# A change to a kernel

A Trainium2 kernel in raw Bass. Each change is traced through the code before it is run; then its result is given, and at the end why.

## The inputs

The reference program's inputs, by name, type and shape:

~~~text
L0_attn_hidden_states: float32 [4, 1024, 128]
L0_attn_W_in: float32 [512, 128]
L0_attn_W_out: float32 [128, 256]
L0_attn_conv_w_fwd: float32 [256, 4]
L0_attn_conv_b_fwd: float32 [256]
L0_attn_Wx_fwd: float32 [96, 256]
L0_attn_Wdt_fwd: float32 [256, 64]
L0_attn_bdt_fwd: float32 [256]
L0_attn_A_log_fwd: float32 [256, 16]
L0_attn_D_fwd: float32 [256]
L0_attn_conv_w_rev: float32 [256, 4]
L0_attn_conv_b_rev: float32 [256]
L0_attn_Wx_rev: float32 [96, 256]
L0_attn_Wdt_rev: float32 [256, 64]
L0_attn_bdt_rev: float32 [256]
L0_attn_A_log_rev: float32 [256, 16]
L0_attn_D_rev: float32 [256]
L0_ffn_weight: float32 [128, 128]
L0_ffn_ln_gamma: float32 [128]
L0_ffn_ln_beta: float32 [128]
~~~

## The kernel

This version passes the check below. Parts that the changes do not touch are left out, as marked.

~~~python
import concourse.bass as bass
from concourse import mybir
from contextlib import ExitStack
BATCH, SEQ, MODEL = 4, 1024, 128
INNER, STATES, TAPS, RANK = 256, 16, 4, 64
P = 128
DT = INNER // P
CHUNK = 512
CHUNKS = SEQ // CHUNK
TT = CHUNK // P
TILES = BATCH * SEQ // P
FWD, REV = 0, 1
GROUPS = ((FWD, 0), (FWD, 1), (REV, 1), (REV, 0))
NG = len(GROUPS)
RING = 4
QUAD, BLOCK = 4, 32
# ... lines 17 to 53 stand in the diff
    return NPC * b + sum(len(POOL_C[i]) for i in range(s)) + sum(m in POOL_C[s] for m in range(n))
def build(nc, h, w_in, w_out, conv_w_f, conv_b_f, wx_f, wdt_f, bdt_f, alog_f, d_f,
# ... lines 56 to 63 left out
    with ExitStack() as ctx:
        def sb(name, shape, dt=f32):
            return ctx.enter_context(nc.sbuf_tensor(name, shape, dt))
        def pb(name, shape):
            return ctx.enter_context(nc.psum_tensor(name, shape, f32))
        def sem(name):
            return ctx.enter_context(nc.semaphore(name))
        ident = sb("ident", [P, P])
        stack = sb("stack", [P, BLOCK])
        select = sb("select", [P, STATES // QUAD, P])
# ... lines 74 to 92 left out
        PAD = TAPS - 1
        h_t = sb("h_t", [P, PAD + SEQ + PAD])
        silu_z = sb("silu_z", [P, DT, SEQ])
        xs = sb("xs", [P, 2, DT, CHUNK])
        step = sb("step", [P, DT, 2, CHUNK])
        dt, dtx = step[:, :, 0, :], step[:, :, 1, :]
        x_dbl = sb("x_dbl", [P, 2, CHUNK])
# ... lines 100 to 115 stand in the diff
        spread_of = sb("spread_of", [P, 2, TT])
        neg_mean = sb("neg_mean", [P, TT])
        rstd = sb("rstd", [P, 2, TT])
# ... lines 119 to 125 stand in the diff
        w_in_raw = ch[:, 0, :, :].rearrange("p a t -> p (a t)")[:, 0:4 * P].rearrange("p (q m) -> p q m", q=4)
        w_out_raw = ch[:, 1, 0, 0:INNER]
        wx_raw = ch[:, 1, 1, :].rearrange("p (g e) -> p g e", g=2)
# ... lines 129 to 135 stand in the diff
        rstd_last = ch[:, 1, 0, 0:TILES]
# ... lines 137 to 142 stand in the diff
        c_ps = pb("c_ps", [P, 2, CHUNK])
        pre = pb("pre", [P, CHUNK])
        (w_in_in, conv_in, w_raw_in, weights_in, dt_cols_in, cols_in, ident_zero, ident_ready, pads_ready, raw_zero, half_ready, small_dve, select_ready, weights_ps,
         weights_sb, a_ps, a_log_ready, a_exp, a_ready, diag_ready, h_in_ready, h_res_ready, ht_ps, ht_sb, z_ps,
         z_raw, silu_z_ready, scaled_ready, w_conv_ps, w_conv_sb, conv_ps, conv_sb, xs_ready, x_dbl_ps, x_dbl_sb,
         u_ps, u_taken, dt_ready, dtx_ready, first_dt, first_dtx, conv_b_in, h_first_in,
         rows_stored, dbx_ready, da_ready, scanned, carried, c_ps_ready, ch_vector,
# ... lines 150 to 156 stand in the diff
             "u_ps u_taken dt_ready dtx_ready first_dt first_dtx conv_b_in h_first_in "
             "rows_stored dbx_ready da_ready scanned carried c_ps_ready ch_vector "
# ... lines 159 to 166 stand in the diff
            return (b, s + 1) if s + 1 < NG else (b + 1, 0)
        def before(b, s):
            return (b, s - 1) if s else (b - 1, NG - 1)
        def prepares(prepare, b, s, n, last):
            nxt = following(b, s)
# ... lines 172 to 187 left out
        def chunk_of(s):
            c = GROUPS[s][1]
            return slice(c * CHUNK, (c + 1) * CHUNK)
        def in_scan_order(ap, s):
            return ap if GROUPS[s][0] == FWD else ap[:, ::-1]
# ... lines 193 to 202 left out
        def _(sp):
# ... lines 204 to 235 left out
            def store_rows(b, s):
                sp.wait_ge(x_dbl_sb, NG * b + s + 1)
                sp.dma_start(bc_rows[s].rearrange("n c t -> c n t"), x_dbl[0:2 * STATES, s % 2, :]).then_inc(rows_stored, 16)
            def load_step(b, s, r):
                group = NG * b + s
                if group == 0 and r < 2:
                    sp.wait_ge(first_dtx, 1)
                else:
# ... lines 244 to 250 stand in the diff
                    sp.dma_start(step_rep[:, r, e].rearrange("p c t -> p (c t)"),
                                 rows.unsqueeze(1).to_broadcast([BLOCK, QUAD, 2 * CHUNK])).then_inc(step_in[r], 16)
            def load_bc(b, s, k):
# ... lines 254 to 264 stand in the diff
            def store_x1(b, h_e):
                e = 2 * b + h_e
                sp.wait_ge(x1_ready, TT * (e + 1))
                sp.dma_start(x1_rows[:, x1_tiles(e), :], xn[:]).then_inc(x1_stored, 16)
            def batch(b, first, last):
                for s in range(NG):
                    group = NG * b + s
                    nxt = following(b, s)
# ... lines 273 to 275 left out
                    if s == 0 and not last:
                        sp.wait_ge(ht_ps, CHUNKS * (b + 1))
                        sp.dma_start(h_in[:], tokens_of(b + 1)).then_inc(h_in_ready, 16)
                    if s == 2:
                        if not first:
                            sp.wait_ge(resid_ready, CHUNKS * b)
# ... lines 282 to 311 stand in the diff
                else:
                    sp.wait_ge(final_ready, c + 1)
                sp.dma_start(out_tiles[:, piece_tiles(c), :], z_last[:, piece_tiles(c), :]).then_inc(stored, 16)
            sp.wait_ge(stored, 16 * len(LAST_PIECES))
        @block.gpsimd
        def _(pool):
# ... lines 318 to 323 left out
            nc.gpsimd.memset(h_t[:, PAD + SEQ:], 0.0).then_inc(pads_ready, 1)
            nc.gpsimd.memset(half[:], -0.5).then_inc(half_ready, 1)
# ... lines 326 to 332 stand in the diff
                if not (group == 0 and n < RING):
                    pool.wait_ge(scanned, 2 * (UNITS * group + n - RING + 1))
                nc.gpsimd.tensor_tensor(dbx[:, n % RING], dtx_rep[:, r],
                                        b_rep[:, s % 2, k, :].unsqueeze(1).to_broadcast([P, 2, CHUNK]),
                                        ALU.mult).then_inc(dbx_ready, 1)
            def times_c(b, s, n):
                group, k = NG * b + s, quad_of(n)
                pool.wait_ge(bc_in[s % 2][k], 16 * (group // 2 + 1))
                pool.wait_ge(scanned, 2 * (UNITS * group + n + 1))
                if not (group == 0 and n < RING):
                    pool.wait_ge(summed, UNITS * group + n - RING + 1)
                nc.gpsimd.tensor_tensor(ch[:, n % RING], hs[:, n % RING],
                                        c_rep[:, s % 2, k, :].unsqueeze(1).to_broadcast([P, 2, CHUNK]),
                                        ALU.mult).then_inc(ch_pool, 1)
# ... lines 347 to 354 left out
            def both_norms(e):
# ... lines 356 to 367 left out
                nc.gpsimd.tensor_tensor(bias[:], rstd[:], neg_mean[:].unsqueeze(1).to_broadcast([P, 2, TT]),
                                        ALU.mult).then_inc(bias_ready, 1)
            def batch(b, first, last):
                for s in range(NG):
                    for n in range(UNITS):
# ... lines 373 to 379 stand in the diff
                            times_step(*following(b, s))
                        if s == NG - 1 or (s == 0 and not first):
# ... lines 382 to 410 left out
        def _(act):
            nc.scalar.preload_act_table_set(SILU)
            def copy_ht(b, c):
                act.wait_ge(ht_ps, CHUNKS * b + c + 1)
                bank = c_ps[:, c, :] if isinstance(b, int) and b == 0 else pre[:]
                nc.scalar.copy(h_t[:, PAD + c * CHUNK:PAD + (c + 1) * CHUNK], bank).then_inc(ht_sb, 1)
            def copy_w_conv(g, half):
                act.wait_ge(w_conv_ps, 2 * g + half + 1)
                bank = y_ps[:, half, :] if g == FWD else pre[:]
                nc.scalar.copy(w_conv[:, g, 2 * half:2 * half + 2, :].rearrange("p k e -> p (k e)"), bank).then_inc(w_conv_sb, 1)
# ... lines 421 to 427 stand in the diff
                q = NG * b + s
                g, c = GROUPS[s]
                par = s % 2
                zero = isinstance(q, int) and q == 0
                if stage in ("take conv0", "take conv1"):
# ... lines 433 to 437 left out
                    bank = c_ps[:, 0, :] if zero and a else pre[:]
# ... lines 439 to 442 left out
                if stage == "copy x_dbl":
                    act.wait_ge(x_dbl_ps, q + 1)
# ... lines 445 to 451 stand in the diff
                    act.wait_ge(u_ps, 2 * q + a + 1)
                    if not zero and a == 0:
                        act.wait_ge(dt_ready, q)
                    bank = c_ps[:, 1, :] if zero and a else pre[:]
                    nc.scalar.activation(u[:, a], bank, ACT.Identity, bias=bdt[:, g, a:a + 1]).then_inc(u_taken, 1)
                if stage == "softplus":
                    act.wait_ge(u_taken, 2 * (q + 1))
                    if q:
# ... lines 460 to 468 stand in the diff
                nc.scalar.activation(part, part, ACT.Silu).then_inc(silu_z_ready, 1)
            def keep_state(b, s, n):
                act.wait_ge(scanned, DT * (UNITS * (NG * b + s) + n + 1))
                nc.scalar.copy(carry[:, :, n:n + 1],
                               hs[:, n % RING, :, last_column(s):last_column(s) + 1]).then_inc(carried, 1)
            def normalise(b_e, h_e):
                e = 2 * b_e + h_e
# ... lines 476 to 481 stand in the diff
            def keep_x1(b_e, h_e):
                e = 2 * b_e + h_e
                if e:
                    act.wait_ge(x1_stored, 16 * e)
                for j in range(TT):
                    nc.scalar.activation(xn[:, j, :], resid[:, j, :], ACT.Identity, scale=rstd[:, 0, j:j + 1],
                                         bias=bias[:, 0, j:j + 1]).then_inc(x1_ready, 1)
            def norm_out(b_e, h_e):
# ... lines 490 to 496 stand in the diff
                for s in range(NG):
                    group = NG * b + s
# ... lines 499 to 501 left out
                    for n in range(UNITS):
                        first_half, last_half = 2 * n, 2 * n + 1
                        if n in (FIRST_STAGES["silu"], LATER_STAGES["softplus"]):
                            last_half += EXPS_AHEAD
                        if n - 1 in (FIRST_STAGES["silu"], LATER_STAGES["softplus"]):
# ... lines 507 to 521 stand in the diff
                        elif n < 2 and s in (1, 3):
                            keep_state(b, s - 1, n - 2 + UNITS)
# ... lines 524 to 529 stand in the diff
                            if n == PROJECTIONS_READ[f"z{j}"] and s == j // 2:
                                copy_z(b, j)
                        if s == 2 and not last:
# ... lines 533 to 535 left out
                        if s == NG - 1 or (s == 0 and not first):
                            of, h_e = (b, 0) if s else (b - 1, 1)
# ... lines 538 to 574 left out
            act.wait_ge(a_ready, 1)
# ... lines 576 to 581 stand in the diff
            act.wait_ge(x1_stored, 16 * (2 * BATCH - 1))
            for j in range(TT):
                nc.scalar.activation(xn[:, j, :], pre[:, j * P:(j + 1) * P], ACT.Identity, scale=rstd[:, 0, j:j + 1],
                                     bias=bias[:, 0, j:j + 1]).then_inc(x1_ready, 1)
            for c in range(len(LAST_PIECES) - 1):
                act.wait_ge(bias_last_ready, c + 1)
                for j in LAST_PIECES[c]:
                    for t in range(TT):
                        m = j * TT + t
                        ins = nc.scalar.activation(z_last[:, m, :], last_bank(j)[:, t * P:(t + 1) * P], ACT.Identity,
                                                   scale=rstd_last[:, m:m + 1], bias=bias_last[:, m:m + 1])
                ins.then_inc(final_ready, 1)
        @block.vector
        def _(dve):
# ... lines 596 to 647 left out
            def constants():
                dve.wait_ge(a_exp, 1)
                nc.vector.tensor_scalar(neg_a[:], neg_a[:], -1.0, None, ALU.mult).then_inc(a_ready, 1)
                for g in range(2):
                    for a in range(DT):
                        nc.vector.tensor_scalar(diag_d[:, g, a, :], ident[:], d_col[:, g, a:a + 1], None,
# ... lines 654 to 689 stand in the diff
                dve.wait_ge(h_res_ready, 16 * (b + 1))
                dve.wait_ge(o_ps, e + 1)
# ... lines 692 to 700 left out
            def mean(b, h_e):
# ... lines 702 to 705 left out
                for j in range(TT):
                    ins = nc.vector.bn_aggr(mv[:, j, :], stats[:, j, :])
                ins.then_inc(mv_ready, 1)
            def largest(b, h_e):
                e = 2 * b + h_e
# ... lines 711 to 717 stand in the diff
                    group = NG * b + s
                    g, c = GROUPS[s]
                    starts = s in (0, 2)
                    for n in range(UNITS):
# ... lines 722 to 729 stand in the diff
                                    wait_c_product(dve, *before(b, s), n - RING + UNITS)
                                if n >= RING and starts:
                                    dve.wait_ge(carried, UNITS * (2 * b + s // 2) + n - RING + 1)
                                elif n < RING and not starts:
                                    dve.wait_ge(carried, UNITS * (2 * b + s // 2) + n - RING + UNITS + 1)
                            if starts:
                                initial = 0.0
                            else:
                                initial = carry[:, e, n:n + 1]
# ... lines 739 to 746 stand in the diff
                            residual(*closing)
# ... lines 748 to 773 left out
            constants()
            dve.wait_ge(cols_in, 16 * 4)
            scale_w_in(REV)
            batches(dve, batch)
            times_c(BATCH - 1, NG - 1, UNITS - 1)
            gate_half(BATCH - 1, 1)
            dve.wait_ge(o_ps, 2 * BATCH)
            for j in range(TT):
                nc.vector.bn_stats(stats[:, j, :], pre[:, j * P:(j + 1) * P]).then_inc(stats_ready, 1)
            mean(BATCH - 1, 1)
            dve.wait_ge(mv_ready, 2 * BATCH)
            nc.vector.tensor_scalar(spread_of[:, 1, :], mv[:, :, 1], 1.0 + LN2_EPS, LN1_EPS * LN2_EPS,
                                    ALU.mult, ALU.add).then_inc(last_spread, 1)
# ... lines 787 to 793 left out
            gamma, inverse, scale_out, scale, limit, minus_limit = (tiny[:, k:k + 1] for k in range(5, 11))
# ... lines 795 to 801 left out
            nc.vector.tensor_scalar(scale_out, gamma, tiny[:, 2:3], 1.0 / QB, ALU.mult, ALU.mult).then_inc(small_dve, 1)
            nc.vector.tensor_scalar(limit, gamma, (QB - QUANT_EPS) / QB, None, ALU.mult).then_inc(small_dve, 1)
            small[0] += 3
# ... lines 805 to 810 stand in the diff
            nc.vector.tensor_scalar(w_q_scaled, w_q[:], scale, None, ALU.mult).then_inc(wq_scaled, 1)
            for j in LAST_ORDER[1:]:
                clip(j)
            def last_statistics(c):
# ... lines 815 to 821 left out
                for m in range(tiles.start, tiles.stop):
                    ins = nc.vector.bn_aggr(mv_last[:, m, :], stats_last[:, m, :])
# ... lines 824 to 845 left out
        def _(pe):
# ... lines 847 to 926 left out
            def replicate_a():
                pe.wait_ge(dt_cols_in, 16 * 6)
                for a in range(DT):
                    for j in range(QUAD):
                        at = (QUAD * a + j) * 2 * STATES
                        ins = nc.tensor.matmul(da_ps[:, 0, at:at + 2 * STATES], spread[:, j, :], a_log[:, :, a, :], start=True, stop=True)
                ins.then_inc(a_ps, 1)
            def make_u(b, s, a):
                q = NG * b + s
                bank = pre[:]
                if a == 0:
                    pe.wait_ge(x_dbl_sb, q + 1)
                elif isinstance(q, int) and q == 0:
                    bank = c_ps[:, 1, :]
                else:
                    pe.wait_ge(u_taken, 2 * q + 1)
                nc.tensor.matmul(bank, wdt_t[:, GROUPS[s][0], a, :], x_dbl[:, s % 2, :], start=True, stop=True).then_inc(u_ps, 1)
            def broadcast_c(b, s, n):
# ... lines 945 to 955 stand in the diff
                wait_c_product(pe, b, s, n + 1)
# ... lines 957 to 963 stand in the diff
                if s == 0 and first:
                    pe.wait_ge(weights_sb, 2)
                    pe.wait_ge(diag_ready, 4)
                elif s == 0:
                    pe.wait_ge(g_ready, CHUNKS * b)
# ... lines 969 to 976 left out
            def output_product(b, h_e, last):
# ... lines 978 to 981 left out
                elif h_e == 0:
                    pe.wait_ge(u_taken, 2 * (NG * (b + 1) + 1))
                elif last:
                    pe.wait_ge(xn_sb, e)
                else:
# ... lines 987 to 995 stand in the diff
                if isinstance(b, int) and b == BATCH - 1:
                    pe.wait_ge(resid_ready, e + 1)
                elif h_e == 0:
# ... lines 999 to 1001 left out
                for t in range(TT):
                    ins = nc.tensor.transpose(pre[:, t * P:(t + 1) * P], xhat[:, t, :], ident[:])
                ins.then_inc(xn_ps, 1)
            def batch(b, first, last):
                before_conv = ((z_raw, DT * CHUNKS * b + 2), (z_raw, DT * CHUNKS * (b + 1)),
                               (ht_sb, CHUNKS * (b + 2)), (resid_ready, 2 * b + 1))
# ... lines 1008 to 1015 stand in the diff
                                    make_u(*following(b, s), a)
                        for a in range(DT):
                            if n == CONVOLVE[s][a] and not (last and s >= NG - 2):
                                convolve(*following(*following(b, s)), a, before_conv[s])
                        if s == NG - 1 or (s == 0 and not first):
                            of, h_e = (b, 0) if s else (b - 1, 1)
# ... lines 1022 to 1025 left out
                        if first and s == 0 and n in TRANSPOSE_REV:
                            half = TRANSPOSE_REV.index(n)
# ... lines 1028 to 1038 left out
                        if n == 1 and NG * b + s:
                            add_units(*before(b, s), UNITS - 2)
                        if n == CLOSING["start sum"]:
# ... lines 1042 to 1047 stand in the diff
            warm_up(10)
            transpose_h(0, 0)
# ... lines 1050 to 1061 left out
            replicate_a()
            pe.wait_ge(weights_sb, 4)
# ... lines 1064 to 1069 stand in the diff
                    pe.wait_ge(h_res_ready, 16 * BATCH)
                    pe.wait_ge(xn_sb, 2 * BATCH - 1)
                    nc.tensor.matmul(pre[:], ident[:], h_res[:, 0:TT, :].rearrange("p t m -> p (t m)"), start=True, stop=False)
                    pe.wait_ge(g_half, 1)
# ... lines 1074 to 1080 stand in the diff
            def start_last(j):
                if j == LAST_PIECES[-1][0]:
# ... lines 1083 to 1089 stand in the diff
            last_output_half(1)
            pe.wait_ge(ch_vector, NVC * BATCH)
            pe.wait_ge(scanned, 2 * UNITS * NG * BATCH)
# ... lines 1093 to 1095 left out
            for t in range(TT):
                ins = nc.tensor.transpose(da_ps[:, 2, t * P:(t + 1) * P], xhat[:, t, :], ident[:])
# ... lines 1098 to 1130 left out
~~~

## The check

Each version is built for the chip and then run in the instruction-level simulator with its race detector on. The run must end, and the outputs must be finite and agree with the reference within bounds. A version can fail by a data race, a semaphore race, a deadlock, NaN or inf, wrong values, a read of memory that it has not written, or a refusal by the build. The simulator fills memory that was never written with NaN and refuses most reads of bytes that still belong to an earlier tile.

## Change 1, to the kernel above

~~~diff
--- before.py
+++ after.py
@@ -17,37 +17,61 @@
 UNITS = STATES // QUAD * INNER // BLOCK // 2
 TRANSPOSE_REV, COPY_REV = (4, 5), (5, 6)
 FIRST_STAGES = {"silu": 14, "x_dbl": 15}
-LATER_STAGES = {"copy x_dbl": 0, "u0": 1, "u1": 2, "take u0": 2, "take u1": 4, "softplus": 5, "dtx": 6}
-CONVOLVE = ((9, 10), (8, 10), (9, 11), (6, 8))
-CONVOLVE_READ = ((10, 12), (9, 12), (10, 13), (7, 10))
-PROJECTIONS = {"z0": 5, "z1": 7, "z2": 4, "z3": 6, "h0": 4, "h1": 6}
-PROJECTIONS_READ = {"z0": 6, "z1": 8, "z2": 5, "z3": 7, "h0": 5, "h1": 8}
+LATER_STAGES = {"copy x_dbl": 0, "u0": 1, "u1": 2, "take u0": 2, "take u1": 3, "softplus": 5, "dtx": 6}
+CONVOLVE = ((7, 11), (7, 11), (7, 11), (7, 11))
+CONVOLVE_READ = ((9, 12), (9, 12), (9, 13), (9, 12))
+PROJECTIONS = {"z0": 5, "z1": 6, "z2": 4, "z3": 5, "h0": 4, "h1": 5}
+PROJECTIONS_READ = {"z0": 6, "z1": 7, "z2": 5, "z3": 6, "h0": 5, "h1": 6}
 CLOSING = {"save": 3, "start sum": 3, "gate": 2, "output": 4, "residual": 5, "mean": 6, "deviation": 6,
-           "scale": 8, "keep": 9, "transpose": 12, "affine": 14, "largest": 14}
+           "scale": 8, "keep": 9, "transpose": 13, "affine": 14, "largest": 15}
 EXPS_AHEAD = 1
 B_AHEAD = 3
 DA_BANKS = 3
-POOL_C = ((1, 4, 8, 11, 13),) * (NG - 1) + ((1, 4, 8, 11, 14),)
+STATE_QUADS = ((0, 1, 2, 3), (0, 3, 1, 2))
+TOKEN_QUAD = 3
+B_QUADS = STATES // QUAD - 1
+DA_SLOTS = 6
+TOKENS_TAKEN = (10, 15)
+TOKENS_SCALED = ((11, 12, 13, 14), (0, 1, 2, 3))
+FIRST_TOKENS_TAKEN = 2
+FIRST_TOKENS_SCALED = ((0, 1), (2, 3))
+POOL_C = ((1, 2, 3, 5, 9, 12, 13),) * NG
 NPC = sum(len(units) for units in POOL_C)
 NVC = NG * UNITS - NPC
-C_BANKS = 2
 LN1_EPS, LN2_EPS, QUANT_EPS, QB = 1e-5, 1e-3, 1e-5, 128.0
 ROUND = 1.5 * 2.0 ** 23
 EXP, SILU, SOFTPLUS = "exp_and_others", "silu_and_others", "softplus"
 def half_of(n):
     return n // (UNITS // DT)
+def place_of(n):
+    return n % (UNITS // DT) // 2
 def quad_of(n):
-    return n % (UNITS // DT) // 2
+    return STATE_QUADS[half_of(n)][place_of(n)]
+def by_token(n):
+    return quad_of(n) == TOKEN_QUAD
+TOKEN_UNITS = tuple(n for n in range(UNITS) if by_token(n))
+TOKEN_HALVES = 2 * len(TOKEN_UNITS)
+def token_half(group, n, e):
+    return TOKEN_HALVES * group + 2 * TOKEN_UNITS.index(n) + e
+def scan_of_token_half(j):
+    group, at = divmod(j, TOKEN_HALVES)
+    return 2 * UNITS * group + 2 * TOKEN_UNITS[at // 2] + at % 2
+def pool_b(b, s, n=0):
+    return (UNITS - len(TOKEN_UNITS)) * (NG * b + s) + sum(not by_token(m) for m in range(n))
 def slot_of(n):
     return 2 * half_of(n) + n % 2
 def column_block(n, e):
     return slice(BLOCK * (2 * (n % 2) + e), BLOCK * (2 * (n % 2) + e + 1))
 def last_of_slot(r):
     return (r // 2) * (UNITS // DT) + 6 + r % 2
-def last_of_quad(k):
-    return UNITS // DT + 2 * k + 1
 def vector_c(b, s, n=0):
     return NVC * b + sum(UNITS - len(POOL_C[i]) for i in range(s)) + sum(m not in POOL_C[s] for m in range(n))
+def for_vector(s, n):
+    return n not in POOL_C[s] or n ^ 1 not in POOL_C[s]
+def c_banks(b, s, n=0):
+    whole = sum(for_vector(i, m) for i in range(NG) for m in range(0, UNITS, 2))
+    return (whole * b + sum(for_vector(i, m) for i in range(s) for m in range(0, UNITS, 2))
+            + sum(for_vector(s, m) for m in range(0, n, 2)))
 def joined(s, n):
     return n not in POOL_C[s] and n ^ 1 not in POOL_C[s]
 def pool_c(b, s, n=0):
@@ -100,16 +124,18 @@
         u = sb("u", [P, DT, CHUNK])
         step_rep = sb("step_rep", [P, 2 * DT, 2, 2, CHUNK])
         dt_rep, dtx_rep = step_rep[:, :, :, 0, :], step_rep[:, :, :, 1, :]
-        bc_rep = sb("bc_rep", [P, 2, STATES // QUAD, 2, CHUNK])
+        bc_rep = sb("bc_rep", [P, 2, B_QUADS, 2, CHUNK])
         b_rep, c_rep = bc_rep[:, :, :, 0, :], bc_rep[:, :, :, 1, :]
         dbx = sb("dbx", [P, RING, DT, CHUNK])
         hs = sb("hs", [P, RING, DT, CHUNK])
         ch = sb("ch", [P, RING, DT, CHUNK])
         carry = sb("carry", [P, 2, UNITS])
         y_fwd = sb("y_fwd", [P, DT, CHUNK])
-        gated = sb("gated", [P, DT, CHUNK])
+        b_cols = sb("b_cols", [P, 2, TT, QUAD])
+        dbx_tok = sb("dbx_tok", [P, TT, INNER, QUAD])
+        da_sb = sb("da_sb", [P, DA_SLOTS, CHUNK])
         w_scaled = [y_fwd[:, :, :].rearrange("p a (k m) -> p (a k) m", m=P).rearrange("p (k a) m -> p k a m", a=DT),
-                    gated[:, :, :].rearrange("p a (k m) -> p (a k) m", m=P).rearrange("p (k a) m -> p k a m", a=DT)]
+                    silu_z[:, 1, :].rearrange("p (k a m) -> p k a m", a=DT, m=P)]
         resid = sb("resid", [P, TT, P])
         stats = sb("stats", [P, TT, 6])
         mv = sb("mv", [P, TT, 2])
@@ -119,7 +145,6 @@
         bias = sb("bias", [P, 2, TT])
         xhat = sb("xhat", [P, TT, P])
         xn = sb("xn", [P, TT, P])
-        xn_t = sb("xn_t", [P, TILES * P])
         part_max = sb("part_max", [P, TILES // TT])
         half = sb("half", [P, TILES])
         tiny = sb("tiny", [P, 16])
@@ -129,7 +154,10 @@
         wdt_raw = ch[:, 2, 0, :].rearrange("p (g a r) -> p g a r", g=2, a=DT)
         spread = resid[:]
         a_rows = xn[:, 0:2, :].rearrange("p t m -> p (t m)").rearrange("p (k i) -> p k i", i=QUAD)
+        xn_t = step_rep[:, 0:DT].rearrange("p r e c t -> p (r e c t)")
+        xhat_row = xhat[:, :, :].rearrange("p t m -> p (t m)")
         x1_last = bc_rep[:, 0].rearrange("p k c t -> p (k c t)").rearrange("p (j m) -> p j m", m=P)
+        x1_latest = y_fwd[:, 0, :].rearrange("p (t m) -> p t m", m=P)
         z_last = hs[:, :, :, :].rearrange("p a b t -> p (a b t)").rearrange("p (j m) -> p j m", m=P)
         stats_last = ch[:, 0, 0, 0:TILES * 6].rearrange("p (j s) -> p j s", s=6)
         mv_last = ch[:, 0, 1, 0:TILES * 2].rearrange("p (j s) -> p j s", s=2)
@@ -137,6 +165,7 @@
         bias_last = ch[:, 1, 1, 0:TILES]
         w_q_scaled = ch[:, 2, 0, 0:P]
         x1_rows = nc.dram_tensor("x1_rows", (P, TILES, P), f32).ap()
+        xn_rows = nc.dram_tensor("xn_rows", (P, (BATCH - 1) * SEQ), f32).ap()
         bc_rows = nc.dram_tensor("bc_rows", (NG, STATES, 2, CHUNK), f32).ap()
         y_ps = pb("y_ps", [P, DT, CHUNK])
         da_ps = pb("da_ps", [P, DA_BANKS, CHUNK])
@@ -150,7 +179,8 @@
          ch_pool, summed, y_saved, g_ready, o_ps, resid_ready, stats_ready, mv_ready,
          spread_ready, rstd_ready, bias_ready, x1_ready, x1_stored, x1_in, xn_ready, xn_ps, xn_sb, max_ready, all_max,
          w_sum, w_sum_all, wq_ready, wq_scaled, bias_last_ready, clipped, out_ps, mv_last_ready,
-         rstd_last_ready, final_ready, stored, g_half, last_spread, last_rstd, x1_sum, final_dve) = [sem(n) for n in (
+         rstd_last_ready, final_ready, stored, g_half, last_spread, last_rstd, x1_sum, final_dve,
+         dtx_t_ps, tokens_scaled, dbx_ps, xn_stored, xn_in) = [sem(n) for n in (
              "w_in_in conv_in w_raw_in weights_in dt_cols_in cols_in ident_zero ident_ready pads_ready raw_zero half_ready small_dve select_ready weights_ps "
              "weights_sb a_ps a_log_ready a_exp a_ready diag_ready h_in_ready h_res_ready ht_ps ht_sb z_ps "
              "z_raw silu_z_ready scaled_ready w_conv_ps w_conv_sb conv_ps conv_sb xs_ready x_dbl_ps x_dbl_sb "
@@ -159,8 +189,10 @@
              "ch_pool summed y_saved g_ready o_ps resid_ready stats_ready mv_ready "
              "spread_ready rstd_ready bias_ready x1_ready x1_stored x1_in xn_ready xn_ps xn_sb max_ready all_max "
              "w_sum w_sum_all wq_ready wq_scaled bias_last_ready clipped out_ps mv_last_ready "
-             "rstd_last_ready final_ready stored g_half last_spread last_rstd x1_sum final_dve").split()]
-        bc_in = [[sem(f"bc_in{half}_{k}") for k in range(STATES // QUAD)] for half in range(2)]
+             "rstd_last_ready final_ready stored g_half last_spread last_rstd x1_sum final_dve "
+             "dtx_t_ps tokens_scaled dbx_ps xn_stored xn_in").split()]
+        bc_in = [[sem(f"bc_in{half}_{k}") for k in range(B_QUADS)] for half in range(2)]
+        b_cols_in = [sem(f"b_cols_in{half}") for half in range(2)]
         step_in = [sem(f"step_in{r}") for r in range(2 * DT)]
         block = ctx.enter_context(nc.Block())
         def following(b, s):
@@ -244,7 +276,7 @@
                     sp.wait_ge(dtx_ready, group + 1)
                 if group:
                     sp.wait_ge(da_ready, 2 * (UNITS * (group - 1) + last_of_slot(r) + 1))
-                    sp.wait_ge(dbx_ready, UNITS * (group - 1) + last_of_slot(r) + 1)
+                    sp.wait_ge(dbx_ready, pool_b(*before(b, s), last_of_slot(r) + 1))
                 for e in range(2):
                     k = BLOCK * (2 * (r % 2) + e)
                     rows = step[k:k + BLOCK, r // 2].rearrange("p c t -> p (c t)")
@@ -254,11 +286,25 @@
                 group = NG * b + s
                 sp.wait_ge(rows_stored, 16 * (group + 1))
                 if group >= 2:
-                    sp.wait_ge(dbx_ready, UNITS * (group - 1))
+                    sp.wait_ge(dbx_ready, pool_b(*before(b, s)))
                     sp.wait_ge(ch_pool, pool_c(*before(b, s)))
                 rows = bc_rows[s, QUAD * k:QUAD * (k + 1)].rearrange("n c t -> n (c t)")
                 sp.dma_start(bc_rep[:, s % 2, k].rearrange("p c t -> p (c t)"),
                              rows.unsqueeze(0).to_broadcast([BLOCK, QUAD, 2 * CHUNK])).then_inc(bc_in[s % 2][k], 16)
+            def load_b_cols(b, s):
+                group = NG * b + s
+                sp.wait_ge(rows_stored, 16 * (group + 1))
+                if group >= 2:
+                    sp.wait_ge(tokens_scaled, TT * QUAD * (group - 1))
+                rows = bc_rows[s, QUAD * TOKEN_QUAD:QUAD * (TOKEN_QUAD + 1), 0, :]
+                for t in range(TT):
+                    sp.dma_start(b_cols[:, s % 2, t, :], rows[:, t * P:(t + 1) * P].rearrange("i p -> p i"),
+                                 allow_slow_non_contiguous=True).then_inc(b_cols_in[s % 2], 16)
+            def xn_columns(e):
+                return slice(SEQ * (e // 2) + (1 - e % 2) * CHUNK, SEQ * (e // 2) + (2 - e % 2) * CHUNK)
+            def store_xn(e):
+                sp.wait_ge(xn_sb, e + 1)
+                sp.dma_start(xn_rows[:, xn_columns(e)], xhat_row).then_inc(xn_stored, 16)
             def x1_tiles(e):
                 tile = TILES // BATCH * (e // 2) + (1 - e % 2) * TT
                 return slice(tile, tile + TT)
@@ -282,30 +328,41 @@
                         sp.dma_start(h_res[:], tokens_of(b)).then_inc(h_res_ready, 16)
                     if not (last and s == NG - 1):
                         store_rows(*nxt)
-                        for k in range(STATES // QUAD):
+                        for k in range(B_QUADS):
                             load_bc(*nxt, k)
+                        load_b_cols(*nxt)
                         load_step(*nxt, 0)
                         load_step(*nxt, 1)
                     if last and s == NG - 1:
-                        sp.wait_ge(dbx_ready, UNITS * group)
+                        sp.wait_ge(dbx_ready, pool_b(b, s))
                         sp.wait_ge(ch_pool, pool_c(b, s))
                         sp.wait_ge(x1_stored, 16 * (2 * BATCH - 2))
                         sp.dma_start(x1_last[:, 0:TILES - 2 * TT, :], x1_rows[:, 0:TILES - 2 * TT, :]).then_inc(x1_in, 16)
+                    if last and s == NG - 1:
+                        sp.wait_ge(dbx_ready, pool_b(b, s, UNITS // DT))
+                        sp.wait_ge(da_ready, 2 * UNITS * group + UNITS)
+                        sp.wait_ge(xn_stored, 16 * (2 * BATCH - 2))
+                        sp.dma_start(xn_t[:, 0:(BATCH - 1) * SEQ], xn_rows).then_inc(xn_in, 16)
                     if s == NG - 1:
                         store_x1(b, 0)
+                        if not last:
+                            store_xn(2 * b)
                     if s == 0 and not first:
                         store_x1(b - 1, 1)
+                        store_xn(2 * b - 1)
             store_rows(0, 0)
             load_bc(0, 0, 0)
             load_step(0, 0, 0)
             load_step(0, 0, 1)
-            for k in range(1, STATES // QUAD):
+            load_b_cols(0, 0)
+            for k in range(1, B_QUADS):
                 load_bc(0, 0, k)
             for r in (2, 3):
                 load_step(0, 0, r)
             batches(sp, batch)
             sp.wait_ge(x1_stored, 16 * (2 * BATCH - 1))
-            sp.dma_start(x1_last[:, TILES - TT:, :], x1_rows[:, TILES - TT:, :]).then_inc(x1_in, 16)
+            sp.wait_ge(summed, UNITS * (NG * BATCH - 1) + 1)
+            sp.dma_start(x1_latest, x1_rows[:, TILES - TT:, :]).then_inc(x1_in, 16)
             for c in range(len(LAST_PIECES)):
                 if c == len(LAST_PIECES) - 1:
                     sp.wait_ge(final_dve, 1)
@@ -326,7 +383,7 @@
             pool.wait_ge(half_ready, 1)
             def times_b(b, s, n):
                 group, r, k = NG * b + s, slot_of(n), quad_of(n)
-                if k == 0:
+                if place_of(n) == 0:
                     pool.wait_ge(step_in[r], 2 * 16 * (group + 1))
                 if half_of(n) == 0:
                     pool.wait_ge(bc_in[s % 2][k], 16 * (group // 2 + 1))
@@ -373,7 +430,8 @@
                         if n - 1 in POOL_C[s]:
                             times_c(b, s, n - 1)
                         if n + B_AHEAD < UNITS:
-                            times_b(b, s, n + B_AHEAD)
+                            if not by_token(n + B_AHEAD):
+                                times_b(b, s, n + B_AHEAD)
                         elif not (last and s == NG - 1):
                             times_b(*following(b, s), n + B_AHEAD - UNITS)
                         if n == LATER_STAGES["dtx"] and not (last and s == NG - 1):
@@ -421,7 +479,7 @@
             def copy_z(b, j):
                 a, c = divmod(j, CHUNKS)
                 if j == 0 and not (isinstance(b, int) and b == 0):
-                    act.wait_ge(g_ready, CHUNKS * b)
+                    act.wait_ge(o_ps, CHUNKS * b)
                 act.wait_ge(z_ps, DT * CHUNKS * b + j + 1)
                 nc.scalar.copy(silu_z[:, a, c * CHUNK:(c + 1) * CHUNK], pre[:]).then_inc(z_raw, 1)
             def prepare(b, s, stage):
@@ -445,7 +503,7 @@
                     if q >= 2:
                         act.wait_ge(u_ps, 2 * (q - 1))
                         act.wait_ge(rows_stored, 16 * (q - 1))
-                        act.wait_ge(c_ps_ready, UNITS // 2 * (q - 1))
+                        act.wait_ge(c_ps_ready, c_banks(*divmod(q - 1, NG)))
                     nc.scalar.copy(x_dbl[:, par, :], pre[:]).then_inc(x_dbl_sb, 1)
                 if stage in ("take u0", "take u1"):
                     a = int(stage[-1])
@@ -460,9 +518,21 @@
                         for k in range(2 * DT):
                             act.wait_ge(step_in[k], 2 * 16 * q)
                         act.wait_ge(dtx_ready, q)
+                        act.wait_ge(dtx_t_ps, 2 * q)
                     nc.scalar.preload_act_table_set(SOFTPLUS)
                     nc.scalar.activation(dt, u[:], ACT.Softplus).then_inc(dt_ready, 1)
                     nc.scalar.preload_act_table_set(EXP)
+            def scale_tokens(b, s, f, at, slots):
+                group = NG * b + s
+                act.wait_ge(dtx_t_ps, 2 * group + f + 1)
+                act.wait_ge(b_cols_in[s % 2], 16 * TT * (group // 2 + 1))
+                if group:
+                    act.wait_ge(dbx_ps, TOKEN_HALVES * group)
+                share = 2 * QUAD // slots
+                for m in range(share * at, share * (at + 1)):
+                    t, i = divmod(m, QUAD)
+                    nc.scalar.activation(dbx_tok[:, 2 * f + t, :, i], c_ps[:, 1, t * INNER:(t + 1) * INNER], ACT.Identity,
+                                         scale=b_cols[:, s % 2, 2 * f + t, i:i + 1]).then_inc(tokens_scaled, 1)
             def silu_of_z(b, c):
                 act.wait_ge(z_raw, DT * CHUNKS * (b + 1))
                 part = silu_z[:, :, c * CHUNK:(c + 1) * CHUNK]
@@ -476,6 +546,8 @@
                 act.wait_ge(bias_ready, e + 1)
                 if e:
                     act.wait_ge(xn_ps, e)
+                    act.wait_ge(max_ready, e)
+                    act.wait_ge(xn_stored, 16 * e)
                 for j in range(TT):
                     nc.scalar.activation(xhat[:, j, :], resid[:, j, :], ACT.Identity, scale=rstd[:, 1, j:j + 1],
                                          bias=bias[:, 1, j:j + 1]).then_inc(xn_ready, 1)
@@ -490,7 +562,10 @@
                 e = 2 * b_e + h_e
                 act.wait_ge(xn_ps, e + 1)
                 col = (SEQ * b_e + (1 - h_e) * CHUNK)
-                dst = xn_t[:, col:col + CHUNK] if isinstance(col, int) else xn_t[:, bass.ds(col, CHUNK)]
+                dst = xhat_row
+                if b_e == BATCH - 1:
+                    act.wait_ge(dbx_ready, pool_b(b_e, NG - 1, UNITS // DT))
+                    dst = xn_t[:, col:col + CHUNK]
                 nc.scalar.activation(dst, pre[:], ACT.Identity,
                                      scale=gamma_col[:], bias=beta_col[:]).then_inc(xn_sb, 1)
             def batch(b, first, last):
@@ -507,15 +582,21 @@
                             first_half += EXPS_AHEAD
                         for half in range(first_half, last_half + 1):
                             unit, e = divmod(half, 2)
-                            if half >= DA_BANKS:
+                            bank = da_ps[:, half % DA_BANKS, :]
+                            if by_token(unit):
+                                j = token_half(group, unit, e)
+                                bank = da_sb[:, j % DA_SLOTS, :]
+                                if j >= DA_SLOTS:
+                                    act.wait_ge(scanned, scan_of_token_half(j - DA_SLOTS) + 1)
+                            elif half >= DA_BANKS:
                                 act.wait_ge(scanned, 2 * UNITS * group + half - DA_BANKS + 1)
                             elif not (first and s == 0):
                                 same_bank = max(k for k in range(2 * UNITS) if k % DA_BANKS == half)
                                 act.wait_ge(scanned, 2 * UNITS * (group - 1) + same_bank + 1)
                             r, k = slot_of(unit), quad_of(unit)
-                            if k == 0 and e == 0:
+                            if place_of(unit) == 0 and e == 0:
                                 act.wait_ge(step_in[r], 2 * 16 * (group + 1))
-                            nc.scalar.activation(da_ps[:, half % DA_BANKS, :], dt_rep[:, r, e, :], ACT.Exp,
+                            nc.scalar.activation(bank, dt_rep[:, r, e, :], ACT.Exp,
                                                  scale=neg_a[:, half_of(unit), 2 * (unit % 2) + e, g, k:k + 1]).then_inc(da_ready, 1)
                         if n >= 2 and s in (0, 2):
                             keep_state(b, s, n - 2)
@@ -524,6 +605,13 @@
                         if n == CLOSING["save"] and s == 1:
                             act.wait_ge(summed, UNITS * group)
                             nc.scalar.copy(y_fwd[:], y_ps[:]).then_inc(y_saved, 1)
+                        for f in range(2):
+                            if group == 0 and n in FIRST_TOKENS_SCALED[f]:
+                                scale_tokens(b, s, f, FIRST_TOKENS_SCALED[f].index(n), len(FIRST_TOKENS_SCALED[f]))
+                        if group and n in TOKENS_SCALED[1]:
+                            scale_tokens(b, s, 1, TOKENS_SCALED[1].index(n), len(TOKENS_SCALED[1]))
+                        if n in TOKENS_SCALED[0] and not (last and s == NG - 1):
+                            scale_tokens(*following(b, s), 0, TOKENS_SCALED[0].index(n), len(TOKENS_SCALED[0]))
                         if first and s == 0 and n in COPY_REV:
                             copy_w_conv(REV, COPY_REV.index(n))
                         for j in range(DT * CHUNKS):
@@ -576,6 +664,7 @@
             act.wait_ge(cols_in, 16 * 4)
             batches(act, batch)
             act.wait_ge(xn_ps, 2 * BATCH)
+            act.wait_ge(dbx_ready, pool_b(BATCH, 0))
             nc.scalar.activation(xn_t[:, SEQ * (BATCH - 1):SEQ * (BATCH - 1) + CHUNK], da_ps[:, 2, :], ACT.Identity,
                                  scale=gamma_col[:], bias=beta_col[:]).then_inc(xn_sb, 1)
             act.wait_ge(bias_ready, 2 * BATCH)
@@ -654,36 +743,34 @@
                                                 ALU.mult).then_inc(diag_ready, 1)
             def times_c(b, s, n):
                 group = NG * b + s
-                dve.wait_ge(c_ps_ready, (UNITS * group + n) // 2 + 1)
+                dve.wait_ge(c_ps_ready, c_banks(b, s, n - n % 2) + 1)
                 dve.wait_ge(scanned, 2 * (UNITS * group + n + 1))
                 if not (group == 0 and n < RING):
                     dve.wait_ge(summed, UNITS * group + n - RING + 1)
                 nc.vector.tensor_tensor(ch[:, n % RING], hs[:, n % RING],
-                                        c_ps[:, n // 2 % C_BANKS, :].unsqueeze(1).to_broadcast([P, 2, CHUNK]),
+                                        c_ps[:, 0, :].unsqueeze(1).to_broadcast([P, 2, CHUNK]),
                                         ALU.mult).then_inc(ch_vector, 1)
             def times_c_pair(b, s, n):
                 group = NG * b + s
-                dve.wait_ge(c_ps_ready, (UNITS * group + n) // 2 + 1)
+                dve.wait_ge(c_ps_ready, c_banks(b, s, n - n % 2) + 1)
                 dve.wait_ge(scanned, 2 * (UNITS * group + n + 2))
                 if not (group == 0 and n < RING):
                     dve.wait_ge(summed, UNITS * group + n - RING + 2)
                 nc.vector.tensor_tensor(ch[:, n % RING:n % RING + 2].rearrange("p u e t -> p (u e) t"),
                                         hs[:, n % RING:n % RING + 2].rearrange("p u e t -> p (u e) t"),
-                                        c_ps[:, n // 2 % C_BANKS, :].unsqueeze(1).to_broadcast([P, 4, CHUNK]),
+                                        c_ps[:, 0, :].unsqueeze(1).to_broadcast([P, 4, CHUNK]),
                                         ALU.mult).then_inc(ch_vector, 2)
             def gate(b, s):
                 e = 2 * b + (1 if s == 3 else 0)
                 dve.wait_ge(summed, UNITS * (NG * b + s + 1))
                 dve.wait_ge(silu_z_ready, e + 1)
-                if not (isinstance(e, int) and e == 0):
-                    dve.wait_ge(o_ps, e)
-                nc.vector.tensor_tensor(gated[:], y_ps[:], silu_z[:, :, chunk_of(s)], ALU.mult).then_inc(g_ready, 1)
+                part = silu_z[:, :, chunk_of(s)]
+                nc.vector.tensor_tensor(part, y_ps[:], part, ALU.mult).then_inc(g_ready, 1)
             def gate_half(b, a):
                 dve.wait_ge(summed, UNITS * (NG * b + 3) + UNITS // DT * (a + 1))
                 dve.wait_ge(silu_z_ready, 2 * b + 2)
-                dve.wait_ge(o_ps, 2 * b + 1)
-                nc.vector.tensor_tensor(gated[:, a, :], y_ps[:, a, :], silu_z[:, a, chunk_of(3)],
-                                        ALU.mult).then_inc(g_ready if a else g_half, 1)
+                part = silu_z[:, a, chunk_of(3)]
+                nc.vector.tensor_tensor(part, y_ps[:, a, :], part, ALU.mult).then_inc(g_ready if a else g_half, 1)
             def residual(b, h_e):
                 e = 2 * b + h_e
                 tile0 = (1 - h_e) * TT
@@ -711,7 +798,7 @@
                 dve.wait_ge(xn_sb, e + 1)
                 col = SEQ * b + (1 - h_e) * CHUNK
                 slot = part_max[:, e:e + 1] if isinstance(e, int) else part_max[:, bass.ds(e, 1)]
-                src = xn_t[:, col:col + CHUNK] if isinstance(col, int) else xn_t[:, bass.ds(col, CHUNK)]
+                src = xn_t[:, col:col + CHUNK] if b == BATCH - 1 else xhat_row
                 nc.vector.tensor_reduce(slot, src, X, ALU.max, apply_absolute_value=True).then_inc(max_ready, 1)
             def batch(b, first, last):
                 for s in range(NG):
@@ -722,8 +809,14 @@
                         for e in range(2):
                             idx = UNITS * group + n
                             dve.wait_ge(da_ready, 2 * idx + e + 1)
+                            factor, term = da_ps[:, (2 * n + e) % DA_BANKS, :], dbx[:, n % RING, e, :]
+                            if by_token(n):
+                                j = token_half(group, n, e)
+                                dve.wait_ge(dbx_ps, j + 1)
+                                factor, term = da_sb[:, j % DA_SLOTS, :], factor
                             if e == 0:
-                                dve.wait_ge(dbx_ready, idx + 1)
+                                if not by_token(n):
+                                    dve.wait_ge(dbx_ready, pool_b(b, s, n + 1))
                                 if n >= RING:
                                     wait_c_product(dve, b, s, n - RING)
                                 elif group:
@@ -739,8 +832,7 @@
                                 if e == 0 and n >= RING:
                                     dve.wait_ge(carried, UNITS * (2 * b + s // 2) + n + 1)
                             nc.vector.tensor_tensor_scan(in_scan_order(hs[:, n % RING, e, :], s),
-                                                         in_scan_order(da_ps[:, (2 * n + e) % DA_BANKS, :], s),
-                                                         in_scan_order(dbx[:, n % RING, e, :], s),
+                                                         in_scan_order(factor, s), in_scan_order(term, s),
                                                          initial, ALU.mult, ALU.add).then_inc(scanned, 1)
                         closing = (b, 0) if s == NG - 1 else (b - 1, 1) if s == 0 and not first else None
                         if closing and n == CLOSING["residual"]:
@@ -805,6 +897,7 @@
             chained(nc.vector.tensor_scalar(minus_limit, gamma, -(QB - QUANT_EPS) / QB, None, ALU.mult))
             nc.vector.scalar_tensor_tensor(scale, inverse, QB, scale_out, ALU.mult, ALU.mult).then_inc(small_dve, 1)
             small[0] += 1
+            dve.wait_ge(xn_in, 16)
             clip(LAST_ORDER[0])
             dve.wait_ge(small_dve, small[0])
             dve.wait_ge(wq_ready, 1)
@@ -945,11 +1038,9 @@
                 group = NG * b + s
                 if n == 0:
                     pe.wait_ge(x_dbl_sb, group + 1)
-                if n >= 2 * C_BANKS:
-                    pe.wait_ge(ch_vector, vector_c(b, s, n - 2 * C_BANKS + 2))
-                elif group:
-                    pe.wait_ge(ch_vector, vector_c(*before(b, s), n - 2 * C_BANKS + 2 + UNITS))
-                nc.tensor.matmul(c_ps[:, n // 2 % C_BANKS, :], select[:, quad_of(n), :], x_dbl[:, s % 2, :],
+                if n or group:
+                    pe.wait_ge(ch_vector, vector_c(b, s, n))
+                nc.tensor.matmul(c_ps[:, 0, :], select[:, quad_of(n), :], x_dbl[:, s % 2, :],
                                  start=True, stop=True).then_inc(c_ps_ready, 1)
             def add_units(b, s, n):
                 wait_c_product(pe, b, s, n)
@@ -957,7 +1048,7 @@
                 for m in (n, n + 1):
                     for e in range(2):
                         ins = nc.tensor.matmul(y_ps[column_block(m, e), half_of(m), :], stack[:], ch[:, m % RING, e, :],
-                                               start=False, stop=quad_of(m) == STATES // QUAD - 1 and s != 1)
+                                               start=False, stop=place_of(m) == STATES // QUAD - 1 and s != 1)
                     ins.then_inc(summed, 1)
             def start_sum(b, s, first):
                 g, c = GROUPS[s]
@@ -987,9 +1078,33 @@
                     pe.wait_ge(u_taken, 2 * (NG * (b + 1) + 2))
                 for t in range(TT):
                     for a in range(DT):
-                        ins = nc.tensor.matmul(pre[:, t * P:(t + 1) * P], gated[:, a, t * P:(t + 1) * P],
+                        at = (1 - h_e) * CHUNK + t * P
+                        ins = nc.tensor.matmul(pre[:, t * P:(t + 1) * P], silu_z[:, a, at:at + P],
                                                w_mix_t[:, a, :], start=a == 0, stop=a == DT - 1)
                 ins.then_inc(o_ps, 1)
+            def take_tokens(b, s, f):
+                group = NG * b + s
+                pe.wait_ge(dtx_ready, group + 1)
+                if group == 0:
+                    pe.wait_ge(first_dtx, 1)
+                    pe.wait_ge(u_taken, 2)
+                if 2 * group + f:
+                    pe.wait_ge(tokens_scaled, 2 * QUAD * (2 * group + f))
+                for t in range(2):
+                    for a in range(DT):
+                        ins = nc.tensor.transpose(c_ps[:, 1, t * INNER + a * P:t * INNER + (a + 1) * P],
+                                                  dtx[:, a, (2 * f + t) * P:(2 * f + t + 1) * P], ident[:])
+                ins.then_inc(dtx_t_ps, 1)
+            def turn_tokens(b, s, n, e):
+                group = NG * b + s
+                half = 2 * n + e
+                pe.wait_ge(tokens_scaled, TT * QUAD * (group + 1))
+                pe.wait_ge(scanned, 2 * UNITS * group + half - DA_BANKS + 1)
+                at = P * half_of(n) + BLOCK * (2 * (n % 2) + e)
+                for t in range(TT):
+                    ins = nc.tensor.transpose(da_ps[:, half % DA_BANKS, t * P:(t + 1) * P],
+                                              dbx_tok[:, t, at:at + BLOCK, :].rearrange("p d i -> p (d i)"), ident[:])
+                ins.then_inc(dbx_ps, 1)
             def transpose_norm(b, h_e):
                 e = 2 * b + h_e
                 pe.wait_ge(xn_ready, TT * (e + 1))
@@ -1008,8 +1123,10 @@
                 before_x_dbl = ((xn_sb, 2 * b) if not first else None, None, None, (xn_sb, 2 * b + 1))
                 for s in range(NG):
                     for n in range(UNITS):
-                        if n % 2 == 0:
-                            broadcast_c(b, s, n)
+                        if n % 2 and for_vector(s, n):
+                            broadcast_c(b, s, n - 1)
+                        if n + 1 in TOKEN_UNITS:
+                            turn_tokens(b, s, n + 1, 0)
                         if not (last and s == NG - 1):
                             for a in range(DT):
                                 if n == LATER_STAGES[f"u{a}"]:
@@ -1042,6 +1159,13 @@
                             start_sum(b, s, first)
                         if n % 2 and n >= 3:
                             add_units(b, s, n - 3)
+                        if n + 1 in TOKEN_UNITS:
+                            turn_tokens(b, s, n + 1, 1)
+                        if NG * b + s == 0 and n == FIRST_TOKENS_TAKEN:
+                            take_tokens(b, s, 1)
+                        for f in range(2):
+                            if n == TOKENS_TAKEN[f] and not (last and s == NG - 1):
+                                take_tokens(*following(b, s), f)
             def warm_up(times):
                 for k in range(times):
                     nc.tensor.transpose(da_ps[:, 0, k % TT * P:(k % TT + 1) * P], ident[:], ident[:])
@@ -1064,6 +1188,7 @@
             convolve(0, 1, 0, (u_taken, 2))
             convolve(0, 1, 1, None)
             make_x_dbl(0, 1)
+            take_tokens(0, 0, 0)
             batches(pe, batch)
             def last_output_half(a):
                 if a == 0:
@@ -1074,7 +1199,7 @@
                 else:
                     pe.wait_ge(g_ready, 2 * BATCH)
                 for t in range(TT):
-                    ins = nc.tensor.matmul(pre[:, t * P:(t + 1) * P], gated[:, a, t * P:(t + 1) * P],
+                    ins = nc.tensor.matmul(pre[:, t * P:(t + 1) * P], silu_z[:, a, t * P:(t + 1) * P],
                                            w_mix_t[:, a, :], start=False, stop=a == DT - 1 and t == TT - 1)
                 if a:
                     ins.then_inc(o_ps, 1)
@@ -1083,7 +1208,7 @@
                     kept = xn[:]
                 else:
                     pe.wait_ge(x1_in, 16 * 2)
-                    kept = x1_last[:, j * TT:(j + 1) * TT, :]
+                    kept = x1_latest if j == BATCH * CHUNKS - 1 else x1_last[:, j * TT:(j + 1) * TT, :]
                 nc.tensor.matmul(last_bank(j), ident[:], kept.rearrange("p t m -> p (t m)"), start=True, stop=False)
             last_output_half(0)
             add_units(BATCH - 1, NG - 1, UNITS - 2)
~~~

### Trace

1. The diff in order.
- Constants: UNITS = 4·256/32/2 = 16. STATE_QUADS and TOKEN_QUAD make TOKEN_UNITS = (6, 7, 10, 11). B_QUADS = 3, DA_SLOTS = 6. The stage, CONVOLVE, PROJECTIONS, CLOSING and POOL_C tables change.
- Helpers: `pool_b`, `token_half`, `scan_of_token_half`, `for_vector`, `c_banks`.
- SBUF: `bc_rep` shrinks; `gated` and the separate `xn_t` go; `b_cols`, `dbx_tok`, `da_sb` arrive. `xn_t` lies over `step_rep`, `x1_latest` over `y_fwd`. DRAM `xn_rows` is new.
- Semaphores: `dtx_t_ps`, `tokens_scaled`, `dbx_ps`, `xn_stored`, `xn_in`, `b_cols_in`.
- SP: `load_b_cols`, `store_xn`, final reload of `xn_t`.
- Pool: token units skip `times_b`.
- Act: `scale_tokens`, `da_sb` as destination, waits for `xhat` reuse.
- DVE: scan operands, `c_ps[:, 0]`, in-place gate, clip waits on `xn_in`.
- PE: `broadcast_c` on odd n, `take_tokens`, `turn_tokens`, output matmuls from `silu_z`.

2. Does C keep its bank order? Bank 0 of `c_ps` serves pairs 0, 4, 6, 8, 10, 14: (2,3) and (12,13) are wholly in POOL_C. That is 6 broadcasts per group. PE issues them at n = 1, 5, 7, 9, 11, 15, waiting on `vector_c(b, s, n)`. For pair 6 this is 2 past the group base, units 0 and 4, which are the earlier readers. DVE waits `c_banks(b, s, n - n % 2) + 1`, for pair 6 the third broadcast. The `x_dbl` reuse wait `c_banks(*divmod(q - 1, NG))` covers all broadcasts through group q-2, so with integer q it closes.

3. Are the `da_ps` banks shared safely? Unit 6 has halves 12 and 13, in banks 0 and 1. `turn_tokens` waits scanned ≥ 10 and ≥ 11, so halves 9 and 10 have been read. Half 16, written by Act into bank 1, waits scanned ≥ 14, which includes half 13. Halves 20 to 23 repeat this. The exponent goes to `da_sb` slot j % 6. For j = 6 the wait is `scan_of_token_half(0) + 1` = 13, so scan 12 is finished. The scan then has one PSUM and one SBUF operand. This closes.

4. Do the transposed tokens count right? TT·QUAD = 16 activations per group, 8 per f. `c_ps[:, 1]` holds 2·256 = 512 fp32 values, exactly one bank. For a later group, f = 0 is taken at PE n = 10 and scaled at Act n = 11 to 14; f = 1 is taken at PE n = 15, waiting for 8 more increments, and scaled at n = 0 to 3 of the next group. Act n = 11 needs `dbx_ps` ≥ 8(g+1), whose last increment is `turn_tokens(11, 1)` at PE n = 10. That wants scanned ≥ 21, and the exponentials for those halves are already issued. No cycle in the steady state.

5. Group 0 has a different schedule. PE runs `take_tokens(0, 0, 0)` before `batches`, so `dtx_t_ps` becomes 1. Its wait `u_taken` ≥ 2 protects bank 1 from the old u1. The second take is `if NG * b + s == 0 and n == FIRST_TOKENS_TAKEN: take_tokens(b, s, 1)`, at n = 2.
Act n = 0 and n = 1 scale f = 0, four activations each, giving `tokens_scaled` = 8. These need only `dtx_t_ps` ≥ 1 and the b columns, so they complete.

6. What does Act do at n = 2? `FIRST_TOKENS_SCALED[1]` = (2, 3), so it calls `scale_tokens(0, 0, 1, 0, 2)`. That begins with `act.wait_ge(dtx_t_ps, 2 * group + f + 1)`, which is ≥ 2. Only PE's take of f = 1 supplies the second increment.

7. What precedes that take on PE at n = 2? Within the same n, earlier in program order, stands `if n == LATER_STAGES[f"u{a}"]: make_u(*following(b, s), a)`. LATER_STAGES["u1"] = 2, so this is `make_u(0, 1, 1)` with q = 1. The branch for `q == 0` does not apply; the `else` executes `pe.wait_ge(u_taken, 2 * q + 1)`, that is ≥ 3. The take stands after this, at the end of the n body. PE's instruction stream must pass the wait first; the reordering the Trainium skill grants TensorE is only the pull-ahead of LDWEIGHTS, and does not help a later transpose's increment pass an unmet wait.

8. Who raises `u_taken` to 3? Group 0 supplies 2 increments. The third is Act's "take u0" for q = 1, waiting `u_ps` ≥ 3, which PE supplies at n = 1 with `make_u(0, 1, 0)`. LATER_STAGES["take u0"] = 2. Is that stage before or after the scaling on Act?
The call of `prepares` is in left-out lines, but the position can be bounded. In the old numbering `for n in range(UNITS)` is line 502. Lines 503 to 531 are all printed: exponentials, `keep_state`, the y_fwd save, `copy_w_conv`, `copy_z`. None calls `prepares`. Left-out lines 499 to 501 are outside the n loop. The call takes n, so it belongs in the loop, hence after line 531. `scale_tokens` is inserted just after line 526. "take u0" therefore follows it on Act.

9. Could the third increment come early, from Act's prologue? It would need `u_ps` ≥ 3, whose matmul stands at PE n = 1 inside `batches`, after `x_dbl_sb` ≥ 2. The stage table places the Act copy at n = 2, and the one-half lead around "softplus" uses the same n. The body of `prepares` is left out, but this diff does not touch it. No printed line supports an early take.

10. The cycle is then closed: Act n = 2 `scale_tokens` waits `dtx_t_ps` ≥ 2; PE n = 2 must pass `u_taken` ≥ 3 before the second take; Act "take u0" stands after `scale_tokens`. The streams are in order, so timing cannot break it. Later groups escape: their f = 1 take is at n = 15 of the previous group.

11. Remaining places, briefly. The gate writes `silu_z` in place, and `copy_z` now waits `o_ps` ≥ 2b, so both output products of the previous batch have read it. `xhat` reuse waits `xn_ps`, `max_ready` and `xn_stored`. The reload of `xn_t` over `step_rep[:, 0:2]` waits for `da_ready` and `dbx_ready` of the first half; 3·1024 columns fit in 4096. `x1_latest` waits for `summed` past the last group's start matmul, and the final exact tile count is covered by `x1_in` ≥ 32. `w_scaled[REV]` in `silu_z[:, 1]` depends partly on left-out lines. None of these is reached before batch 0's n = 2.

12. Weighing: the cycle at group 0, n = 2 holds on every schedule and comes first. The only uncertainty is the unprinted call of `prepares`, whose place is bounded by the line numbers. The forecast is that Act and PE wait on each other for ever.

Verdict before the run: it deadlocks (chance of passing: 12 in 100).

### Result

The version deadlocked.

~~~text
DeadlockException: Deadlock detected!
simulate(): machine quiescent with 10 timeline(s) still parked — deadlock:
  Core 0: PE waits for ACT, ACT waits for PE.
  Core 0: PE is stuck at I-7263 (Matmult, kernel.py:1036): u_taken (Sem136) is 2 and must be >= 3. ACT I-2027 (Activation, kernel.py:514) would add 1, but comes 6 instructions after I-2020, where ACT is stuck; 29 more instructions would add to it.
  Core 0: ACT is stuck at I-2020 (EventSemaphore, just before kernel.py:534): dtx_t_ps (Sem185) is 1 and must be >= 2. PE I-7271 (Matmult, kernel.py:1095) would add 1, but comes 6 instructions after I-7263, where PE is stuck; 30 more instructions would add to it.
  Core 0: PL is stuck at I-798 (TensorTensor, kernel.py:401): scanned (Sem146) is 6 and must be >= 8. DVE I-4679 (TensorScalarPtr, kernel.py:834) would add 1, but comes 1 instruction after I-4678, where DVE is stuck; 505 more instructions would add to it.
  Core 0: DVE is stuck at I-4678 (EventSemaphore, just before kernel.py:834): da_ready (Sem145) is 6 and must be >= 7. ACT I-2029 (Activation, kernel.py:599) would add 1, but comes 7 instructions after I-2020, where ACT is stuck; 505 more instructions would add to it.
  Core 0: SP is stuck at I-120 (EventSemaphore, just before kernel.py:283): dtx_ready (Sem138) is 1 and must be >= 2. PL I-815 (TensorTensor, kernel.py:411) would add 1, but comes 10 instructions after I-798, where PL is stuck; 14 more instructions would add to it.
~~~

## Trying a fix

Steps 5 to 10 found it. PE I-7263 is `make_u(0, 1, 1)`, short of `u_taken` 3; ACT I-2020 is the f = 1 `scale_tokens`, short of `dtx_t_ps` 2. `FIRST_TOKENS_TAKEN = 2` set it off. The take must precede that `make_u`: the end of PE's n = 1 suffices.

~~~diff
--- before.py
+++ after.py
@@ -34,5 +34,5 @@
 TOKENS_TAKEN = (10, 15)
 TOKENS_SCALED = ((11, 12, 13, 14), (0, 1, 2, 3))
-FIRST_TOKENS_TAKEN = 2
+FIRST_TOKENS_TAKEN = 1
 FIRST_TOKENS_SCALED = ((0, 1), (2, 3))
 POOL_C = ((1, 2, 3, 5, 9, 12, 13),) * NG
~~~

At n = 1 the take needs `tokens_scaled` ≥ 8, which Act's n = 0 and 1 supply before any u1 is needed. Act then passes its n = 2 scaling and takes u0, so PE's `make_u` at n = 2 is released. The new risk is PE pausing in n = 1, but C pair 0 and u0 of the next group precede that wait. Faults in later groups or the unprinted closing lines, hidden until now, weigh more. Chance of passing: 77 in 100.

The patched version deadlocked.

~~~text
DeadlockException: Deadlock detected!
simulate(): machine quiescent with 49 timeline(s) still parked — deadlock:
  core 0 I-1933: parked on SemWait { wait: SyncWait { sync_type: semaphore, id: 181, ant_name: Some("last_spread"), wait_mode: sem_ge_imm, wait_value: Some(1), wait_reg: None }, receive_overhead_ns: 35 }
  core 0 I-1934: parked on DeviceAcquire { device: Engine { engine: Pool, component: WAIT_STAGE }, role: OTHER, parts: DeviceParts { mask: 65535, mode: 0 } }
  core 0 I-1935: parked on DeviceAcquire { device: Engine { engine: Pool, component: WAIT_STAGE }, role: OTHER, parts: DeviceParts { mask: 65535, mode: 0 } }
  core 0 I-1937: parked on DeviceAcquire { device: Engine { engine: Pool, component: WAIT_STAGE }, role: OTHER, parts: DeviceParts { mask: 65535, mode: 0 } }
[cut]
~~~

### A second try, on top of the first

The first fault is gone: Pool now stands in the tail at `last_spread` ≥ 1, raised by the Vector engine after `gate_half(BATCH - 1, 1)`. The message is cut and names no other engine's wait. That gate needs `summed` = 256, hence PE's tail `add_units` of units 14 and 15. Before the change the last group's POOL_C held 14, so the tail's `times_c` of unit 15 sufficed. Now neither is in POOL_C, so `joined` holds for both; likely the left-out loop multiplies a pair ending at 15 in the next group's iteration, which the last group lacks. Unit 14 is then never multiplied, `ch_vector` stays at NVC * BATCH - 1 = 35, and PE, the gate and `last_spread` never advance. The `POOL_C` line set it off. The tail must issue the pair, as `times_c_pair` does with increment 2; restoring POOL_C would undo the change's split.

~~~diff
--- before.py
+++ after.py
@@ -868,5 +868,5 @@
             scale_w_in(REV)
             batches(dve, batch)
-            times_c(BATCH - 1, NG - 1, UNITS - 1)
+            times_c_pair(BATCH - 1, NG - 1, UNITS - 2)
             gate_half(BATCH - 1, 1)
             dve.wait_ge(o_ps, 2 * BATCH)
~~~

The pair waits for `scanned` = 512, `summed` for units 10 and 11, and the sixth C broadcast of the last group, all issued inside the loops. It completes `ch_vector`, so PE sums units 14 and 15 and the gate runs. If the left-out loop already made this product, the count would run over. The tail's overlays, `xn_t`, `x1_latest` and `z_last`, have not been reached before and carry most of the remaining risk. Chance of passing: 74 in 100.

The patched version passed the check.

The run confirms both one-line repairs together in the simulator; it was not run on a chip. They cure the two waits, give up no part of the change, and add no semaphore. The left-out loop's pairing was a guess, which the pass supports. "NVC * BATCH - 1 = 35" is false: NVC is 36, so it is 143. "have not been reached before" is false of `xn_t`: `norm_out` writes it inside the last batch. It is false of `x1_latest` too: its load waits for `x1_stored` ≥ 112 and `summed` ≥ 241, and the loops supply both before the tail. The tail call still assumes a joined last pair and should follow `joined(NG - 1, UNITS - 1)`.

## Why change 1 failed

For the first fault the rule comes from the code and the message: an increment placed behind an unmet wait on its own stream cannot release a peer on which that wait depends. The Trainium skill page on TensorE has ACT strict FIFO and PE pulling only LDWEIGHTS ahead, so a chip would hang too. Before the change Act had no `scale_tokens`, so this wait of Act on PE did not exist.

The second fault, which the first one hid, has its rule in the code: the products made in the loops and in the tail must add up to the count that PE awaits. `vector_c` and `NVC` follow POOL_C, but the tail call was written by hand for a single unit 15. What protected it was the last group's own entry, which gave unit 14 to Pool. The run with only the first repair stopped in the tail, and the one with the pair as well passed, which bears this out; how the loop treats the pair stays inferred. A chip would wait for the missing increment too.

The trace in hindsight. Steps 5 to 10 decided the first deadlock. Step 8 placed `prepares` by line numbers, its call being left out; the message settles this, since "take u0" comes after the stuck scaling.

Step 11 is false in "None of these is reached before batch 0's n = 2": `scale_w_in(REV)` stands before `batches(dve, batch)`, and the message has DVE past it, at a scan of group 0.

The trace passed over the tail `times_c(BATCH - 1, NG - 1, UNITS - 1)`, although step 2 recounted the pairs from the new POOL_C. With units 14 and 15 joined, the tail has to issue the pair, as the patched version does. The reused buffers of steps 3, 4 and 11 held in the patched version's passing run, in the simulator only.

To carry over. When a software-pipelined kernel gets a special first-trip stage, lay both engines' bodies for that trip side by side and check that no producer stands behind a wait fed by an instruction that the consumer issues later. When a unit table changes, recheck hand-written tail calls that assume which units are paired.
